# A change to a kernel

A Trainium2 kernel in Tile for eight cores. Each change is traced through the code before it is run; then its result is given, and at the end why.

## The inputs

From the reference program:

~~~python
kernel_name = 'mk_hybrid_d1_jaxref_r8_c690c8'
~~~

The reference program's inputs, by name, type and shape, before any split over the cores:

~~~text
L0_attn_a_x: bfloat16 [1, 1024, 256]
L0_attn_a_Wqkv: bfloat16 [256, 768]
L0_attn_a_Wo: bfloat16 [256, 256]
L0_attn_b_W_c: bfloat16 [256, 64]
L0_attn_b_W_cp: bfloat16 [256, 192]
L0_attn_b_W_qc: bfloat16 [192, 2048]
L0_attn_b_W_qr: bfloat16 [192, 1024]
L0_attn_b_W_kc: bfloat16 [64, 2048]
L0_attn_b_W_kr: bfloat16 [256, 64]
L0_attn_b_W_v: bfloat16 [64, 2048]
L0_attn_b_W_o: bfloat16 [2048, 256]
L0_attn_b_W_idx: bfloat16 [256, 1024]
L0_attn_b_W_gate: bfloat16 [256, 8]
L0_attn_b_W_sq: bfloat16 [128, 128]
L0_attn_b_W_sk: bfloat16 [128, 128]
L0_attn_b_W_sv: bfloat16 [128, 128]
L0_attn_b_W_iout: bfloat16 [128, 256]
L0_ffn_w_fc: bfloat16 [1024, 256]
L0_ffn_w_proj: bfloat16 [256, 1024]
~~~

## The kernel

This version passes the check below.

~~~python
import math
import numpy as np
from concourse import bass, mybir
from concourse.kernels.custom_comms.mesh import tile_mesh_einops_device
A = mybir.AluOpType
F = mybir.ActivationFunctionType
X = mybir.AxisListType.X
bf = mybir.dt.bfloat16
f32 = mybir.dt.float32
CORES = ("core_a", "core_b", "hbm")
GROUPS = [list(range(8))]
NEG = -1.0e30
QB, QEPS = 128.0, 1e-6
def input_shard_spec():
    c = CORES
    return {
        "L0_attn_a_x": (None, c, None),
        "L0_attn_b_W_qc": (None, c),
        "L0_attn_b_W_qr": (None, c),
        "L0_attn_b_W_kc": (None, c),
        "L0_attn_b_W_v": (None, c),
        "L0_attn_b_W_o": (c, None),
        "L0_attn_b_W_idx": (None, c),
        "L0_ffn_w_fc": (c, None),
        "L0_ffn_w_proj": (None, c),
    }
def _rope_tables():
    inv = 1.0 / 10000.0 ** (np.arange(0, 64, 2)[:32].astype(np.float32) / 64)
    fr = np.outer(np.arange(1024, dtype=np.float32), inv)
    cos, sin = np.cos(fr).T, np.sin(fr).T
    c2 = np.concatenate([cos, cos], 0)
    s2 = np.concatenate([-sin, sin], 0)
    t = np.concatenate([c2, s2], 1)
    return np.concatenate([t, t], 0).astype(np.float32)
ET = mybir.EngineType
def kernel(tc, ins, outs):
    nc = tc.nc
    out = outs[0]
    from contextlib import ExitStack
    with ExitStack() as ctx:
        cp = ctx.enter_context(tc.sbuf_pool(name="const", bufs=1))
        wp = ctx.enter_context(tc.sbuf_pool(name="work", bufs=3))
        pp = ctx.enter_context(tc.sbuf_pool(name="probs", bufs=4))
        ps_s = ctx.enter_context(tc.psum_pool(name="ps_s", bufs=2))
        ps_t = ctx.enter_context(tc.psum_pool(name="ps_t", bufs=3))
        ps_o = ctx.enter_context(tc.psum_pool(name="ps_o", bufs=1))
        sched = ExitStack()
        ctx.push(sched)
        sched.enter_context(tc.manual_schedule(engines={ET.PE, ET.Activation, ET.DVE, ET.SP, ET.Pool}))
        P = lambda n: ins["L0_attn_b_" + n][:, :]
        def sb(name, shape, dt=bf):
            return cp.tile(shape, dt, name=name)
        def wt(name, shape, dt=bf, tag=None):
            return wp.tile(shape, dt, name=name, tag=tag or name)
        def mbank(name, shape, dt=f32):
            return ps_t.tile(shape, dt, name=name, tag="t")
        def vcopy(o, i):
            nc.vector.tensor_copy(out=o, in_=i)
        def acopy(o, i, scale=1.0):
            nc.scalar.activation(out=o, in_=i, func=F.Copy, scale=scale)
        def mm(o, l, r, start, stop):
            nc.tensor.matmul(o, lhsT=l, rhs=r, start=start, stop=stop)
        x0 = sb("x0", [128, 256])
        nc.sync.dma_start(out=x0[:], in_=ins["L0_attn_a_x"][0])
        eye_d = nc.inline_tensor(np.eye(128, dtype=np.float32), name="eye128")
        idf = sb("idf", [128, 128], f32)
        nc.scalar.dma_start(out=idf[:], in_=eye_d[:])
        pid = nc.sync.partition_id()
        wq = sb("wq", [128, 2, 3, 32])
        wqkv = ins["L0_attn_a_Wqkv"]
        for j in range(3):
            nc.sync.dma_start(
                out=wq[:, :, j, :],
                in_=wqkv[:, bass.ds(pid * 32 + 256 * j, 32)].rearrange("(k p) c -> p k c", p=128))
        wff = sb("wff", [128, 2, 256])
        nc.scalar.dma_start(out=wff[:, 0, :], in_=ins["L0_ffn_w_fc"][:, :])
        nc.scalar.dma_start(out=wff[:, 1, :].rearrange("p (t o) -> p t o", t=2),
                            in_=ins["L0_ffn_w_proj"].rearrange("(t p) o -> p t o", p=128))
        def load(name, shape, src):
            t = sb(name, shape)
            nc.sync.dma_start(out=t[:], in_=src)
            return t
        wqr0 = load("wqr0", [128, 128], P("W_qr")[0:128, :])
        wqr1 = load("wqr1", [64, 128], P("W_qr")[128:192, :])
        wkr = load("wkr", [128, 2, 64], P("W_kr").rearrange("(k p) c -> p k c", p=128))
        wc = load("wc", [128, 2, 64], P("W_c").rearrange("(k p) c -> p k c", p=128))
        wqc0 = load("wqc0", [128, 256], P("W_qc")[0:128, :])
        wqc1 = load("wqc1", [64, 256], P("W_qc")[128:192, :])
        wkc = load("wkc", [64, 256], P("W_kc"))
        wv = load("wv", [64, 256], P("W_v"))
        wcp = load("wcp", [128, 2, 192], P("W_cp").rearrange("(k p) c -> p k c", p=128))
        woa = load("woa", [128, 2, 256], ins["L0_attn_a_Wo"].rearrange("(k p) c -> p k c", p=128))
        wo = load("wo", [128, 2, 256], P("W_o").rearrange("(h p) c -> p h c", p=128))
        wg = load("wg", [128, 2, 8], P("W_gate").rearrange("(k p) c -> p k c", p=128))
        rope_d = nc.inline_tensor(_rope_tables(), name="ropetab")
        rope_v = rope_d.rearrange("p (a t) -> p a t", a=2)
        rto = sb("rto", [128, 2, 128], f32)
        nc.sync.dma_start(out=rto[:], in_=rope_v[:, :, bass.ds(pid * 128, 128)])
        rt = sb("rt", [128, 2, 1024], f32)
        nc.sync.dma_start(out=rt[:], in_=rope_v)
        widx = load("widx", [128, 2, 128], P("W_idx").rearrange("(k p) c -> p k c", p=128))
        wsm = sb("wsm", [128, 4, 128])
        for j, n in enumerate(["W_sq", "W_sk", "W_sv"]):
            nc.sync.dma_start(out=wsm[:, j, :], in_=P(n))
        nc.sync.dma_start(out=wsm[:, 3, :], in_=P("W_iout")[:, 0:128])
        own_d = nc.inline_tensor(np.tile(np.arange(64, dtype=np.float32), (8, 1)), name="ownid")
        own8 = sb("own8", [8, 8], f32)
        nc.sync.dma_start(out=own8[:], in_=own_d[:, bass.ds(pid * 8, 8)])
        tok_d = nc.inline_tensor(np.arange(1, 129, dtype=np.float32).reshape(128, 1), name="tokid")
        tok = sb("tok", [128, 1], f32)
        nc.sync.dma_start(out=tok[:], in_=tok_d[:])
        zero = sb("zero", [128, 512])
        nc.vector.memset(zero[:], 0.0)
        onesf = sb("onesf", [128, 128], f32)
        nc.vector.memset(onesf[:], 1.0)
        mhalf = sb("mhalf", [128, 1], f32)
        nc.vector.memset(mhalf[:], -0.5)
        sgn = sb("sgn", [128, 4], f32)
        nc.vector.memset(sgn[:, 0:2], 1.0)
        nc.vector.memset(sgn[:, 2:4], -1.0)
        onesb = sb("onesb", [128, 128])
        nc.vector.memset(onesb[:], 1.0)
        wqp = sb("wqp", [128, 2, 2, 4, 32])
        nc.vector.memset(wqp[:], 0.0)
        va = sb("va", [128, 8, 2, 17])
        nc.vector.memset(va[:], 1.0)
        kpack = sb("kpack", [128, 322])
        nc.vector.memset(kpack[:, 320:322], 1.0)
        mrow = sb("mrow", [128, 1024])
        nc.gpsimd.memset(mrow[:], 0.0)
        nc.gpsimd.affine_select(out=mrow[:, 896:1024], in_=mrow[:, 896:1024], pattern=[[-1, 128]],
                                compare_op=A.is_ge, fill=NEG, base=0, channel_multiplier=1)
        qz = [sb("qz0", [128, 1024]), sb("qz1", [128, 1024])]
        for t in qz:
            nc.gpsimd.memset(t[:], 0.0)
        kTa = sb("kTa", [128, 1024])
        nc.vector.memset(kTa[64:128, :], 0.0)
        nc.vector.memset(kTa[64:65, :], 1.0)
        idb = sb("idb", [128, 128])
        vcopy(idb[:], idf[:])
        def sbank(name, shape, dt=f32):
            return ps_s.tile(shape, dt, name=name, tag="s")
        def tbank(name, shape, dt=f32):
            return ps_t.tile(shape, dt, name=name, tag="t")
        def warm(n, bank=tbank, cols=512):
            t = bank("warm", [128, cols])
            for _ in range(n):
                mm(t[:], zero[:, 0:128], zero[:, 0:cols], True, True)
        warm(9)
        def meanvar(x_ap, nm):
            st = wt(nm + "s", [128, 6], f32, "bns")
            nc.vector.bn_stats(out=st[:], in_=x_ap)
            mv = wt(nm + "mv", [128, 2], f32, "mv")
            nc.vector.bn_aggr(out=mv[:], in_=st[:])
            return mv
        def rsqrt(v_ap, eps, nm, c=1.0):
            t = wt(nm + "e", [128, 1], f32, "rse")
            nc.vector.tensor_scalar(out=t[:], in0=v_ap, scalar1=c, scalar2=eps, op0=A.mult, op1=A.add)
            r = wt(nm + "r", [128, 1], f32, "rsr")
            nc.gpsimd.tensor_tensor(out=r[:], in0=t[:], in1=mhalf[:], op=A.pow)
            return r
        def transposes(pt, src, n):
            for j in range(n):
                nc.tensor.transpose(pt[:, j, :], in_=src(j), identity=idb[:])
        def gather(dst, src, pat, stream=None):
            tile_mesh_einops_device(tc, dst, src, repeat=pat, replica_groups=GROUPS, stream=stream)
        mv = meanvar(x0[:], "ln0")
        r0 = rsqrt(mv[:, 1:2], 1e-5, "ln0")
        xn = sb("xn", [128, 256])
        nc.vector.tensor_scalar(out=xn[:], in0=x0[:], scalar1=mv[:, 0:1], scalar2=r0[:], op0=A.subtract, op1=A.mult)
        pt = mbank("ptx", [128, 2, 128], bf)
        transposes(pt, lambda j: xn[:, j * 128:(j + 1) * 128], 2)
        xT = sb("xT", [128, 2, 128])
        vcopy(xT[:], pt[:])
        warm(6)
        xTall = sb("xTall", [128, 8, 2, 128])
        gather(xTall[:], xT[:], "R p k t -> S p R k t")
        gsum = sb("gsum", [128, 2], f32)
        for j in range(2):
            junk = wt("gj", [128, 256])
            nc.scalar.activation(out=junk[:], in_=wff[:, j, :], func=F.Abs, accum_out=gsum[:, j:j + 1])
        gsall = sb("gsall", [128, 8, 2], f32)
        gather(gsall[:], gsum[:], "R p k -> S p R k", "b")
        for j in range(2):
            nc.vector.tensor_scalar_mul(
                out=wqp[:, :, j, 0:2, 0:16],
                in0=wq[:, :, j, :].rearrange("p k (h c) -> p k h c", h=2), scalar1=0.25 if j == 0 else 1.0)
        gam = sb("gam", [128, 3, 2], f32)
        gfc, gpj = gam[:, 0, 0:1], gam[:, 0, 1:2]
        tlo = sb("tlo", [128, 2, 256]); thi = sb("thi", [128, 2, 256])
        wpk = sb("wpk", [128, 512])
        wall = sb("wall", [128, 8, 512])
        fills = []
        held = []
        def filler(pe=None, post=None):
            fills.append((pe, post))
        def step():
            while held:
                held.pop()()
            if fills:
                pe, post = fills.pop(0)
                if pe:
                    pe()
                if post:
                    held.append(post)
        hold = {}
        def g_pe():
            gst = wt("gst", [128, 2], f32)
            nc.vector.reduce_sum(out=gst[:], in_=gsall[:].rearrange("p r k -> p k r"), axis=X)
            hold["g"] = mbank("pg", [128, 2])
            mm(hold["g"][:], onesf[:], gst[:], True, True)
        def g_post():
            acopy(gam[:, 0, :], hold["g"][:], 1.0 / 262144)
            nc.gpsimd.tensor_scalar(out=gam[:, 1, :], in0=gam[:, 0, :], scalar1=1e-6, scalar2=0.5, op0=A.add, op1=A.mult)
            nc.gpsimd.tensor_scalar(out=gam[:, 2, :], in0=gam[:, 0, :], scalar1=1e-6, scalar2=-0.5, op0=A.add, op1=A.mult)
            for j in range(2):
                nc.gpsimd.tensor_scalar(out=thi[:, j, :], in0=wff[:, j, :], scalar1=gam[:, 1, j:j + 1], scalar2=None, op0=A.is_gt)
                nc.gpsimd.tensor_scalar(out=tlo[:, j, :], in0=wff[:, j, :], scalar1=gam[:, 2, j:j + 1], scalar2=None, op0=A.is_lt)
            nc.gpsimd.tensor_tensor(out=thi[:], in0=thi[:], in1=tlo[:], op=A.subtract)
        def t_pe():
            hold["t"] = mbank("ptw", [128, 4, 128], bf)
            transposes(hold["t"], lambda j: thi[:, j // 2, (j % 2) * 128:(j % 2) * 128 + 128], 4)
        def t_post():
            vcopy(wpk[:], hold["t"][:].rearrange("p a b -> p (a b)"))
            gather(wall[:], wpk[:], "R p c -> S p R c", "b")
        sc = 1.0 / math.sqrt(192.0)
        wqT = sb("wqT", [128, 2, 320])
        R0 = sb("R0", [128, 384]); R1 = sb("R1", [64, 384])
        wcpT0 = sb("wcpT0", [128, 2, 128]); wcpT1 = sb("wcpT1", [64, 2, 128])
        wqa = sb("wqa", [128, 2, 384])
        wka = sb("wka", [128, 2, 4, 64])
        wcd = sb("wcd", [128, 2, 2, 64])
        wvo = sb("wvo", [128, 256])
        wvoall = sb("wvoall", [128, 8, 256])
        def ropecols(a, b, src, nh):
            s = src.rearrange("p (h d two) -> p h two d", h=nh, two=2)
            nc.gpsimd.tensor_copy(out=a.rearrange("p (h two d) -> p h two d", h=nh, two=2), in_=s)
            b = b.rearrange("p (h two d) -> p h two d", h=nh, two=2)
            nc.gpsimd.tensor_copy(out=b[:, :, 0, :], in_=s[:, :, 1, :])
            nc.gpsimd.tensor_copy(out=b[:, :, 1, :], in_=s[:, :, 0, :])
        def f_pool():
            ropecols(R0[:, 128:256], R0[:, 256:384], wqr0[:], 2)
            ropecols(R1[:, 128:256], R1[:, 256:384], wqr1[:], 2)
            for k in range(2):
                ropecols(wka[:, k, 0, :], wka[:, k, 2, :], wkr[:, k, :], 1)
            nc.gpsimd.tensor_copy(out=wka[:, :, 1, :], in_=wka[:, :, 0, :])
            nc.gpsimd.tensor_copy(out=wka[:, :, 3, :], in_=wka[:, :, 2, :])
            for d in range(2):
                nc.gpsimd.tensor_copy(out=wcd[:, :, d, :], in_=wc[:])
            nc.gpsimd.tensor_copy(out=widxf[:], in_=widx[:])
            nc.gpsimd.tensor_tensor(out=wof[:], in0=wo[:, 0, :], in1=wo[:, 1, :], op=A.add)
        def f_wqT():
            pt = hold["wqT"] = tbank("pwt", [128, 2, 320], bf)
            for h in range(2):
                hs = slice(h * 128, h * 128 + 128)
                nc.tensor.transpose(pt[:, h, 0:128], in_=wqc0[:, hs], identity=idb[:])
                nc.tensor.transpose(pt[:, h, 128:192], in_=wqc1[:, hs], identity=idb[0:64, 0:64])
                nc.tensor.transpose(pt[:, h, 192:256], in_=wkc[:, hs], identity=idb[0:64, 0:64])
                nc.tensor.transpose(pt[:, h, 256:320], in_=wv[:, hs], identity=idb[0:64, 0:64])
        def f_R():
            pr = hold["R"] = tbank("pr", [128, 256])
            for h in range(2):
                o = (1 - h) * 64
                mm(pr[:, o:o + 64], wqT[:, h, 0:128], wqT[:, h, 192:256], True, True)
                mm(pr[0:64, 128 + o:192 + o], wqT[:, h, 128:192], wqT[:, h, 192:256], True, True)
        def f_R_post():
            acopy(R0[:, 0:128], hold["R"][:, 0:128])
            acopy(R1[:, 0:128], hold["R"][0:64, 128:256])
        def f_cpT():
            pt = hold["cp"] = tbank("pcp", [128, 2, 2, 128], bf)
            for k in range(2):
                nc.tensor.transpose(pt[:, 0, k, :], in_=wcp[:, k, 0:128], identity=idb[:])
                nc.tensor.transpose(pt[0:64, 1, k, :], in_=wcp[:, k, 128:192], identity=idb[:])
        def f_cpT_post():
            acopy(wcpT0[:], hold["cp"][:, 0])
            acopy(wcpT1[:], hold["cp"][0:64, 1])
        def f_wqa(k):
            pr = hold["qa"] = mbank("pr2", [128, 384])
            mm(pr[:], wcpT0[:, k, :], R0[:], True, False)
            mm(pr[:], wcpT1[:, k, :], R1[:], False, True)
        def f_wvo():
            pr = hold["vo"] = mbank("pr3", [128, 256])
            for h in range(2):
                mm(pr[h * 64:h * 64 + 64, :], wqT[:, h, 256:320], wo[:, h, :], True, True)
        wsT = sb("wsT", [128, 3, 128])
        BT = sb("BT", [128, 128], f32)
        GT = sb("GT", [128, 128], f32)
        GW = sb("GW", [128, 256], f32)
        widxf = sb("widxf", [128, 2, 128], f32)
        wof = sb("wof", [128, 256], f32)
        widxT = sb("widxT", [128, 2, 128], f32)
        WB = sb("WB", [128, 2, 128], f32)
        def f_sp0():
            hold["s0"] = tbank("psw", [128, 5, 128], bf)
            transposes(hold["s0"], lambda j: wsm[:, j, :] if j < 3 else widx[:, j - 3, :], 5)
        def f_sp0_post():
            acopy(wsT[:], hold["s0"][:, 0:3, :])
            acopy(widxT[:], hold["s0"][:, 3:5, :])
        def f_wb():
            hold["wb"] = tbank("pwb", [128, 2, 128])
            for k in range(2):
                mm(hold["wb"][:, k, :], widxT[:, k, :], BT[:], True, True)
        def f_sp1():
            pr = hold["s1"] = mbank("psb", [128, 256])
            mm(pr[:, 0:128], wsT[:, 1, :], wsT[:, 0, :], True, True)
            mm(pr[:, 128:256], wsm[:, 3, :], wsT[:, 2, :], True, True)
        def f_sp1_post():
            acopy(BT[:], hold["s1"][:, 0:128], 1.0 / math.sqrt(128.0))
            acopy(GT[:], hold["s1"][:, 128:256], 0.125)
        def f_sp2():
            hold["s2"] = mbank("psg", [128, 256])
            mm(hold["s2"][:], GT[:], wof[:], True, True)
        def attention(order, qn, kn, kblk, dv, vaug, orow, post, mode, augq=None):
            units = [(t, h) for t in order for h in range(2)]
            n = len(units)
            S, SM, NM, PR, PT, PS = {}, {}, {}, {}, {}, {}
            ND = {}
            po = {}
            later = None
            def e_s(i):
                t, h = units[i]
                S[i] = ps_s.tile([128, 1024], f32, name="s", tag="s")
                nk = (t + 1) * 128
                for c in range(0, nk, 512):
                    w = min(512, nk - c)
                    mm(S[i][:, c:c + w], qn(t, h), kn(h, c // 512, w), True, True)
            def e_max(i):
                t, h = units[i]
                nk = (t + 1) * 128
                if mode(t, h) == "T":
                    SM[i] = wt("smb", [128, 1024], bf)
                    NM[i] = wt("nmb", [128, 1], bf)
                else:
                    SM[i] = wt("sm", [128, 1024], f32)
                    NM[i] = wt("nm", [128, 1], f32)
                nc.vector.tensor_tensor_reduce(out=SM[i][:, 0:nk], in0=S.pop(i)[:, 0:nk], in1=mrow[:, 1024 - nk:],
                                               scale=-1.0, scalar=-NEG, op0=A.add, op1=A.min, accum_out=NM[i][:])
                if augq is None and i >= 4 and mode(t, h) == "T":
                    ND[i] = wt("ndb", [128, 128], bf)
                    nc.gpsimd.tensor_tensor(out=ND[i][:], in0=mrow[:, 896:1024], in1=NM[i][:].to_broadcast([128, 128]),
                                            op=A.add)
            def e_aug(i):
                t, h = units[i]
                if augq is None or t < 4:
                    return
                pa = mbank("pa", [1, 128])
                mm(pa[:], NM[i][:], idb[:], True, True)
                acopy(augq(t, h), pa[:])
            def e_st(i, b):
                t, h = units[i]
                if mode(t, h) != "T" or b > t:
                    return
                w = min(4, t + 1 - b)
                p = ps_t.tile([128, 4, 128], f32, name="st", tag="t")
                aug = augq is not None and t >= 4
                nd = i in ND and b + w == t + 1
                m = 0 if aug else w - nd
                if m:
                    nc.tensor.matmul(p[:, 0:m, :], lhsT=NM[i][:].to_broadcast([128, 128]),
                                     rhs=idb[:].unsqueeze(1).to_broadcast([128, m, 128]), start=True, stop=False,
                                     skip_group_check=True)
                for kb in range(b, b + w):
                    nc.tensor.matmul(p[:, kb - b, :], lhsT=kblk(kb, h), rhs=qn(t, h), start=m == 0 and kb == b,
                                     stop=(kb == b + w - 1 and kb != t), skip_group_check=True)
                if b + w == t + 1:
                    nc.tensor.matmul(p[:, t - b, :], lhsT=ND[i][:] if nd else mrow[:, 896:1024], rhs=idb[:], start=False,
                                     stop=True, skip_group_check=True)
                PT.setdefault(i, []).append(p)
            def e_exp(i):
                t, h = units[i]
                if mode(t, h) == "T":
                    return
                nk = (t + 1) * 128
                PR[i] = wt("pr_", [128, 1024])
                nc.scalar.activation(out=PR[i][:, 0:nk], in_=SM.pop(i)[:, 0:nk], func=F.Exp, bias=NM.pop(i)[:], scale=-1.0)
            def e_t(i):
                t, h = units[i]
                if mode(t, h) == "T":
                    PS[i] = pp.tile([128, 8, 128], bf, name="pT", tag="pT")
                    for b, p in zip(range(0, t + 1, 4), PT.pop(i)):
                        w = min(4, t + 1 - b)
                        nc.scalar.activation(out=PS[i][:, b:b + w, :], in_=p[:, 0:w, :], func=F.Exp)
                    return
                PT[i] = ps_t.tile([128, 8, 128], bf, name="pt", tag="t")
                p = PR.pop(i)
                transposes(PT[i], lambda j: p[:, j * 128:(j + 1) * 128], t + 1)
            def e_ev(i):
                t, h = units[i]
                if mode(t, h) == "T":
                    return
                PS[i] = pp.tile([128, 8, 128], bf, name="pT", tag="pT")
                (acopy if mode(t, h) == "A" else vcopy)(PS[i][:, 0:t + 1, :], PT.pop(i)[:, 0:t + 1, :])
            def e_pv(i):
                t, h = units[i]
                if h == 0:
                    po[t] = (ps_s if t == order[-1] else ps_o).tile([128, 2, dv + 1], f32, name="po",
                                                                    tag="s" if t == order[-1] else "o")
                p = PS.pop(i)
                for kb in range(t + 1):
                    mm(po[t][:, h, :], p[:, kb, :], vaug(kb, h), kb == 0, kb == t)
            def e_norm(i):
                t, h = units[i]
                if h == 0:
                    return
                rc = wt("rc", [128, 2, 1], f32)
                nc.vector.reciprocal(out=rc[:], in_=po[t][:, :, dv:dv + 1])
                nc.vector.tensor_tensor(out=orow(t), in0=po.pop(t)[:, :, 0:dv], in1=rc[:].to_broadcast([128, 2, dv]),
                                        op=A.mult)
                if later is None:
                    post(t)
                else:
                    later.append(t)
            stages = [(e_s, 0), (e_t, 3), (e_ev, 4), (lambda i: e_st(i, 0), 2), (e_exp, 2), (lambda i: e_st(i, 4), 2),
                      (e_pv, 5), (e_max, 1), (e_norm, 6)]
            if augq is not None:
                stages = [(e_s, 0), (e_t, 4), (e_aug, 2), (lambda i: e_st(i, 0), 3), (lambda i: e_st(i, 4), 3),
                          (e_pv, 6), (e_max, 1), (e_norm, 7)]
            st = lambda i: (e_st(i, 0), e_st(i, 4))
            for i in range(n + 1):
                while augq is not None and held:
                    held.pop()()
                for f, lag in stages:
                    if 0 <= i - lag < n:
                        f(i - lag)
                step()
            if augq is None:
                e_t(n - 2)
            else:
                st(n - 2)
                e_t(n - 3)
                e_pv(n - 5)
            st(n - 1)
            if augq is not None:
                e_t(n - 2)
            later = []
            e_norm(n - 5)
            e_pv(n - 4)
            step()
            e_t(n - 1)
            e_pv(n - 3)
            e_norm(n - 3)
            post(later.pop(0))
            e_pv(n - 2)
            e_pv(n - 1)
            step()
            e_norm(n - 1)
            warm(1, sbank)
            post(later.pop(0))
            warm(1, sbank)
            post(later.pop(0))
        def proj(half):
            cs = slice(half * 512, half * 512 + 512)
            p = {}
            for j in (1, 0):
                p[j] = (ps_t if half else ps_s).tile([128, 512], f32, name="pq", tag="t" if half else "s")
                for k in range(2):
                    mm(p[j][:], wqp[:, k, j].rearrange("p a b -> p (a b)"), xTall[:, half * 4:half * 4 + 4, k, :], k == 0, k == 1)
            (acopy if half else vcopy)(kTa[0:64, cs], p[1][0:64, :])
            acopy(qz[0][0:32, cs], p[0][0:32, :])
            (acopy if half else vcopy)(qz[1][32:64, cs], p[0][32:64, :])
        pvh = {}
        def v_half(b):
            def pe():
                pv = pvh[b] = mbank("pv", [128, 4, 32])
                for t in range(4):
                    for k in range(2):
                        mm(pv[:, t, :], xTall[:, b + t, k, :], wq[:, k, 2, :], k == 0, k == 1)
            def post():
                acopy(va[:, b:b + 4, :, 0:16], pvh[b][:].rearrange("p t (h c) -> p t h c", h=2))
            filler(pe, post)
        oa = sb("oa", [128, 8, 32])
        proj(0)
        proj(1)
        filler()
        filler()
        v_half(0)
        v_half(4)
        filler(g_pe, g_post)
        filler(None, f_pool)
        for _ in range(7):
            filler()
        filler(t_pe, t_post)
        ORDER = [1, 3, 5, 7, 6, 4, 2, 0]
        attention(ORDER,
                  lambda t, h: qz[h][:, t * 128:t * 128 + 128],
                  lambda h, c, w: kTa[:, c * 512:c * 512 + w],
                  lambda kb, h: kTa[:, kb * 128:kb * 128 + 128],
                  16, lambda kb, h: va[:, kb, h, :],
                  lambda t: oa[:, t, :].rearrange("p (h c) -> p h c", h=2), lambda t: None,
                  lambda t, h: "T", lambda t, h: qz[h][64:65, t * 128:t * 128 + 128])
        while fills or held:
            step()
        warm(3)
        nc.scalar.preload_act_table(F.Gelu)
        sched.close()
        ctx.enter_context(tc.manual_schedule(engines={ET.PE, ET.Activation, ET.DVE, ET.SP}))
        oaall = sb("oaall", [128, 8, 32])
        tile_mesh_einops_device(tc, oaall[:], oa[:], rearrange="R p S c -> S p R c", replica_groups=GROUPS)
        oT = sb("oT", [128, 2, 128])
        oa2 = oaall[:].rearrange("p r c -> p (r c)")
        pt = sbank("pto", [128, 2, 128], bf)
        transposes(pt, lambda j: oa2[:, j * 128:(j + 1) * 128], 2)
        vcopy(oT[:], pt[:])
        px = sbank("px", [128, 256])
        for k in range(2):
            mm(px[:], oT[:, k, :], woa[:, k, :], k == 0, k == 1)
        x1 = sb("x1", [128, 256], f32)
        CL = (QB - QEPS) / QB
        def ffn(px, res, x, dst, nm, before, after):
            ex0 = wt(nm + "ex0", [128, 2], f32, "ex0")
            nc.vector.tensor_tensor_reduce(out=x[:], in0=px, in1=res, scale=1.0, scalar=NEG, op0=A.add, op1=A.max,
                                           accum_out=ex0[:, 0:1])
            st = wt(nm + "s", [128, 6], f32, "bns")
            nc.vector.bn_stats(out=st[:], in_=x[:])
            jk0 = wt(nm + "jk0", [128, 256], bf, "jk0")
            nc.vector.tensor_scalar(out=jk0[:], in0=x[:], scalar1=-1.0, scalar2=None, op0=A.mult, op1=A.max,
                                    accum_out=ex0[:, 1:2])
            mv = wt(nm + "mv", [128, 2], f32, "mv")
            nc.vector.bn_aggr(out=mv[:], in_=st[:])
            sg0 = wt(nm + "sg0", [128, 2], f32, "sg0")
            nc.vector.tensor_scalar(out=sg0[:], in0=sgn[:, 1:3], scalar1=mv[:, 0:1], scalar2=-1.0, op0=A.mult, op1=A.mult)
            r12 = rsqrt(mv[:, 1:2], 1e-11, nm + "1", c=1.0 + 1e-6)
            am = wt(nm + "am", [128, 1], f32, "am")
            nc.vector.tensor_tensor_reduce(out=sg0[:], in0=sg0[:], in1=ex0[:], scale=1.0, scalar=0.0, op0=A.add, op1=A.max,
                                           accum_out=am[:])
            s1 = wt(nm + "s1", [128, 1], f32, "s1")
            nc.gpsimd.tensor_tensor(out=s1[:], in0=r12[:], in1=gfc, op=A.mult)
            nc.gpsimd.tensor_tensor(out=s1[:], in0=s1[:], in1=am[:], op=A.mult)
            qa = wt(nm + "qa", [128, 1], f32, "qa")
            nc.vector.reciprocal(out=qa[:], in_=am[:])
            y = wt(nm + "y", [128, 256], bf, "y")
            nc.vector.tensor_scalar(out=y[:], in0=x[:], scalar1=mv[:, 0:1], scalar2=qa[:], op0=A.subtract, op1=A.mult)
            before()
            def clip(o, i):
                nc.vector.tensor_scalar(out=o, in0=i, scalar1=-CL, scalar2=CL, op0=A.max, op1=A.min)
            pt = sbank("pty", [128, 2, 128], bf)
            transposes(pt, lambda j: y[:, j * 128:(j + 1) * 128], 2)
            yT = wt(nm + "yT", [128, 2, 128], bf, "yT")
            clip(yT[:], pt[:])
            gl = wt(nm + "g", [128, 1024], bf, "gl")
            gs = wt(nm + "gs", [128, 2], f32, "gsum")
            ex = wt(nm + "ex", [128, 4], f32, "ex")
            jk = wt(nm + "jk", [128, 1024], bf, "jk")
            nm2 = wt(nm + "m2", [128, 1], f32, "m2")
            for n in range(2):
                ns = slice(n * 512, n * 512 + 512)
                ph = ps_s.tile([128, 512], f32, name=nm + "h", tag="s")
                for k in range(2):
                    mm(ph[:], yT[:, k, :], wall[:, 4 * n:4 * n + 4, k * 128:k * 128 + 128], k == 0, k == 1)
                nc.scalar.activation(out=gl[:, ns], in_=ph[:], func=F.Gelu, scale=s1[:], accum_out=gs[:, n:n + 1])
                nc.vector.tensor_scalar(out=jk[:, ns], in0=gl[:, ns], scalar1=1.0, scalar2=None, op0=A.mult, op1=A.max,
                                        accum_out=ex[:, n:n + 1])
                if n == 1:
                    nc.vector.tensor_scalar(out=nm2[:], in0=gs[:, 0:1], scalar1=gs[:, 1:2], scalar2=-1.0 / 1024,
                                            op0=A.add, op1=A.mult)
                nc.vector.tensor_scalar(out=jk[:, ns], in0=gl[:, ns], scalar1=-1.0, scalar2=None, op0=A.mult, op1=A.max,
                                        accum_out=ex[:, 2 + n:3 + n])
            sq = wt(nm + "sq", [128, 1], f32, "sq")
            jk2 = wt(nm + "jk2", [128, 1024], bf, "jk2")
            nc.scalar.activation(out=jk2[:], in_=gl[:], func=F.Square, bias=nm2[:], accum_out=sq[:])
            after()
            sg = wt(nm + "sg", [128, 4], f32, "sg")
            nc.vector.tensor_scalar(out=sg[:], in0=sgn[:], scalar1=nm2[:], scalar2=None, op0=A.mult)
            am2 = wt(nm + "am2", [128, 1], f32, "am2")
            nc.vector.tensor_tensor_reduce(out=sg[:], in0=sg[:], in1=ex[:], scale=1.0, scalar=0.0, op0=A.add, op1=A.max,
                                           accum_out=am2[:])
            qa2 = wt(nm + "qa2", [128, 1], f32, "qa2")
            nc.vector.reciprocal(out=qa2[:], in_=am2[:])
            y2 = wt(nm + "y2", [128, 1024], bf, "y2")
            y2T = wt(nm + "y2T", [128, 8, 128], bf, "y2T")
            pj = ps_o.tile([128, 256], f32, name=nm + "pj", tag="o")
            pts = []
            for g in range(2):
                nc.vector.tensor_scalar(out=y2[:, g * 512:g * 512 + 512], in0=gl[:, g * 512:g * 512 + 512], scalar1=nm2[:],
                                        scalar2=qa2[:], op0=A.add, op1=A.mult)
                pt = sbank(nm + "pt", [128, 4, 128], bf)
                transposes(pt, lambda j: y2[:, (4 * g + j) * 128:(4 * g + j + 1) * 128], 4)
                pts.append(pt)
            s2 = wt(nm + "s2", [128, 1], f32, "s2")
            nc.gpsimd.tensor_scalar(out=s2[:], in0=sq[:], scalar1=1.0 / 1024, scalar2=1e-6, op0=A.mult, op1=A.add)
            nc.gpsimd.tensor_tensor(out=s2[:], in0=s2[:], in1=mhalf[:], op=A.pow)
            nc.gpsimd.tensor_tensor(out=s2[:], in0=s2[:], in1=gpj, op=A.mult)
            nc.gpsimd.tensor_tensor(out=s2[:], in0=s2[:], in1=am2[:], op=A.mult)
            for g in range(2):
                clip(y2T[:, 4 * g:4 * g + 4, :], pts[g][:])
                for k in range(4 * g, 4 * g + 4):
                    mm(pj[:], y2T[:, k, :], wall[:, k, 256:512], k == 0, k == 7)
            nc.vector.scalar_tensor_tensor(out=dst[:], in0=pj[:], scalar=s2[:], in1=x[:], op0=A.mult, op1=A.add)
        x2 = sb("x2", [128, 256], f32)
        def before1():
            f_cpT()
            f_wqT()
            f_cpT_post()
            acopy(wqT[:], hold["wqT"][:])
            warm(4, sbank)
        def after1():
            nc.scalar.preload_act_table(F.Exp)
            warm(4, sbank)
            f_R()
            f_sp0()
            f_wvo()
            warm(2, sbank)
            f_R_post()
            f_sp0_post()
            acopy(wvo[:], hold["vo"][:])
        ffn(px[:], x0[:], x1, x2, "f1", before1, after1)
        gather(wvoall[:], wvo[:], "R p c -> S p R c", "b")
        for h in range(2):
            f_wqa(h)
            acopy(wqa[:, h, :], hold["qa"][:], sc)
        f_sp1()
        f_sp1_post()
        warm(5, sbank)
        mv = meanvar(x2[:], "ln3")
        r3 = rsqrt(mv[:, 1:2], 1e-5, "ln3")
        x3h = sb("x3h", [128, 256])
        nc.vector.tensor_scalar(out=x3h[:], in0=x2[:], scalar1=mv[:, 0:1], scalar2=r3[:], op0=A.subtract, op1=A.mult)
        pt = sbank("ptx3", [128, 2, 128], bf)
        transposes(pt, lambda j: x3h[:, j * 128:(j + 1) * 128], 2)
        x3T = sb("x3T", [128, 2, 128])
        vcopy(x3T[:], pt[:])
        x3all = sb("x3all", [128, 8, 2, 128])
        gather(x3all[:], x3T[:], "R p k t -> S p R k t")
        pk = ps_s.tile([128, 512], f32, name="pk", tag="s")
        for j, w in enumerate((wka[:, :, 0:2, :], wka[:, :, 2:4, :], wcd[:])):
            w = w.rearrange("p k d c -> p k (d c)")
            for k in range(2):
                mm(pk[:, j * 128:j * 128 + 128], w[:, k, :], x3T[:, k, :], k == 0, k == 1)
        for k in range(2):
            mm(pk[:, 384:448], x3T[:, k, :], wc[:, k, :], k == 0, k == 1)
        t1 = wt("t1k", [128, 128], f32)
        nc.vector.tensor_tensor(out=t1[:], in0=pk[:, 0:128], in1=rto[:, 0, :], op=A.mult)
        t2 = wt("t2k", [128, 128], f32)
        nc.vector.tensor_tensor(out=t2[:], in0=pk[:, 128:256], in1=rto[:, 1, :], op=A.mult)
        nc.vector.tensor_tensor(out=kpack[0:64, 0:128], in0=t1[0:64, :], in1=t2[0:64, :], op=A.add)
        nc.vector.tensor_tensor(out=kpack[64:128, 128:256], in0=t1[64:128, :], in1=t2[64:128, :], op=A.add)
        acopy(kpack[64:128, 0:128], pk[64:128, 256:384])
        acopy(kpack[0:64, 128:256], pk[0:64, 256:384])
        acopy(kpack[:, 256:320], pk[:, 384:448])
        kall = sb("kall", [128, 8, 322])
        gather(kall[:], kpack[:], "R p f -> S p R f", "b")
        x3f = sb("x3f", [128, 256], f32)
        nc.vector.tensor_scalar(out=x3f[:], in0=x2[:], scalar1=mv[:, 0:1], scalar2=r3[:], op0=A.subtract, op1=A.mult)
        x3l = sb("x3l", [128, 256])
        nc.vector.tensor_tensor(out=x3l[:], in0=x3f[:], in1=x3h[:], op=A.subtract)
        f_sp2()
        f_wb()
        acopy(GW[:], hold["s2"][:])
        acopy(WB[:], hold["wb"][:])
        warm(2, sbank)
        pt = mbank("ptl", [128, 2, 128], bf)
        transposes(pt, lambda j: x3l[:, j * 128:(j + 1) * 128], 2)
        x3lT = sb("x3lT", [128, 2, 128])
        acopy(x3lT[:], pt[:])
        qT = [sb("qT0", [128, 1024]), sb("qT1", [128, 1024])]
        pqa = ps_s.tile([128, 2, 512], f32, name="pqa", tag="s")
        pqs = {(0, j): pqa[:, j, :] for j in range(2)}
        pqs[0, 2] = tbank("pq", [128, 512])[:]
        def q_pe(half, j):
            if half:
                pqs[half, j] = tbank("pq", [128, 512])[:]
            o = (128, 256, 0)[j]
            for k in range(2):
                mm(pqs[half, j], wqa[:, k, o:o + 128], x3all[:, half * 4:half * 4 + 4, k, :], k == 0, k == 1)
        qt = {}
        def q_mul(half, j, lo=0, hi=512):
            if (half, j) not in qt:
                qt[half, j] = wt("t%d" % (j + 1), [128, 512], bf)
            o = half * 512
            nc.vector.tensor_tensor(out=qt[half, j][:, lo:hi], in0=pqs[half, j][:, lo:hi], in1=rt[:, j, o + lo:o + hi], op=A.mult)
        def q_add(half, h, lo=0, hi=512):
            r = slice(h * 64, h * 64 + 64)
            o = half * 512
            (nc.gpsimd if h and o + lo else nc.vector).tensor_tensor(out=qT[h][r, o + lo:o + hi], in0=qt[half, 0][r, lo:hi], in1=qt[half, 1][r, lo:hi], op=A.add)
        def q_lat(half, lo=0, hi=512):
            for h in range(2):
                r = slice(64 - h * 64, 128 - h * 64)
                acopy(qT[h][r, half * 512 + lo:half * 512 + hi], pqs[half, 2][r, lo:hi])
        for j in range(3):
            q_pe(0, j)
        pg = mbank("pgate", [8, 128])
        for i, src in enumerate((x3T, x3lT)):
            for k in range(2):
                mm(pg[:], wg[:, k, :], src[:, k, :], i == 0 and k == 0, i == 1 and k == 1)
        gown = sb("gown", [8, 128], f32)
        warm(1, lambda name, shape: ps_o.tile(shape, f32, name=name, tag="o"))
        q_lat(0, 0, 256)
        acopy(gown[:], pg[:])
        q_lat(0, 256, 512)
        for j in range(2):
            q_mul(0, j, 0, 256)
        for h in range(2):
            q_add(0, h, 0, 256)
        for j in range(2):
            q_mul(0, j, 256, 512)
        topl = sb("topl", [8, 8], f32)
        cand = sb("cand", [8, 8, 8], f32)
        lix = sb("lix", [8, 8], mybir.dt.uint32)
        def s0():
            nc.vector.max(out=topl[:], in_=gown[:])
            gather(cand[:], topl[:], "R p t -> S p R t", "b")
        cand2 = cand[:].rearrange("p r t -> p (r t)")
        lif = sb("lif", [8, 8], f32)
        top = sb("top", [8, 8], f32)
        tix = sb("tix", [8, 8], mybir.dt.uint32)
        hit = sb("hit", [8, 8, 8], f32)
        slot = sb("slot", [8, 8], f32)
        dg = sb("dg", [8, 8, 8], f32)
        oh = sb("oh", [128, 64], f32)
        selp = sb("selp", [128, 8, 2, 8], f32)
        selall = sb("selall", [128, 8, 2, 8], f32)
        selx = sb("selx", [128, 2, 8], f32)
        selsu = sb("selsu", [128, 2, 8], f32)
        sel, su = selsu[:, 0, :], selsu[:, 1, :]
        smx = sb("smx", [8, 1], f32)
        sp = sb("sp", [8, 8], f32)
        sl = sb("sl", [8, 1], f32)
        zz = sb("zz", [128, 8], f32)
        zs = sb("zs", [128, 1], f32)
        iosum = sb("iosum", [128, 2], f32)
        dio = sb("dio", [128, 2, 128])
        def s1():
            nc.vector.max(out=top[:], in_=cand2)
            nc.vector.max_index(out=lix[:], in_max=topl[:], in_values=gown[:])
            nc.vector.max_index(out=tix[:], in_max=top[:], in_values=cand2)
        def s2():
            nc.vector.tensor_tensor(out=hit[:], in0=tix[:].unsqueeze(2).to_broadcast([8, 8, 8]),
                                    in1=own8[:].unsqueeze(1).to_broadcast([8, 8, 8]), op=A.is_equal)
            nc.vector.tensor_scalar_add(out=lif[:], in0=lix[:], scalar1=1.0)
            nc.gpsimd.tensor_tensor(out=hit[:], in0=hit[:], in1=lif[:].unsqueeze(1).to_broadcast([8, 8, 8]), op=A.mult)
        def s3():
            nc.vector.reduce_sum(out=slot[:], in_=hit[:], axis=X)
            nc.gpsimd.tensor_tensor(out=dg[:], in0=slot[:].unsqueeze(1).to_broadcast([8, 8, 8]),
                                    in1=idf[0:8, 0:8].unsqueeze(2).to_broadcast([8, 8, 8]), op=A.mult)
        def s5():
            hold["x"] = mbank("pix", [128, 64])
            mm(hold["x"][:], onesf[0:8, :], dg[:].rearrange("p a b -> p (a b)"), True, True)
        def s5p():
            nc.vector.tensor_scalar(out=oh[:], in0=hold["x"][:], scalar1=tok[:], scalar2=None, op0=A.is_equal)
        def s6():
            hold["l"] = mbank("psl", [128, 128])
            for k in range(2):
                mm(hold["l"][:, k * 64:k * 64 + 64], x3f[:, k * 128:k * 128 + 128], oh[:], True, True)
        def s6p():
            acopy(selp[:].rearrange("p s k i -> p k s i"), hold["l"][:].rearrange("p (k s i) -> p k s i", k=2, s=8))
            tile_mesh_einops_device(tc, selall[:], selp[:], rearrange="R p S k i -> S p R k i", replica_groups=GROUPS,
                                    stream="b")
        def s7():
            nc.vector.reduce_sum(out=selx[:], in_=selall[:].rearrange("p r k i -> p k i r"), axis=X)
        def s8():
            hold["i"] = mbank("pi", [128, 2, 8])
            for j, w in enumerate((widxf, WB)):
                for k in range(2):
                    mm(hold["i"][:, j, :], w[:, k, :], selx[:, k, :], k == 0, k == 1)
        def s10():
            hold["S"] = mbank("pS", [8, 8])
            mm(hold["S"][:], sel, su, True, True)
        def s10p():
            nc.vector.reduce_max(out=smx[:], in_=hold["S"][:], axis=X, negate=True)
            nc.scalar.activation(out=sp[:], in_=hold["S"][:], func=F.Exp, bias=smx[:], accum_out=sl[:])
        def s11():
            nc.vector.reciprocal(out=sl[:], in_=sl[:])
        def s12():
            hold["w"] = mbank("pw", [128, 8])
            mm(hold["w"][:], sl[:].to_broadcast([8, 128]), sp[:], True, True)
        def s12p():
            nc.vector.tensor_tensor(out=zz[:], in0=hold["w"][:], in1=sel, op=A.mult)
            nc.vector.reduce_sum(out=zs[:], in_=zz[:], axis=X)
        def s13():
            hold["io"] = mbank("pio", [128, 2])
            for k in range(2):
                mm(hold["io"][:, k:k + 1], GW[:, k * 128:k * 128 + 128], zs[:], True, True)
        def s13p():
            vcopy(obT[:, :, 64:66], hold["io"][:].unsqueeze(1).to_broadcast([128, 8, 2]))
        def s14():
            nc.vector.reduce_sum(out=iosum[:], in_=oball[:, :, 64:66].rearrange("p r c -> p c r"), axis=X)
            for j in range(2):
                nc.vector.tensor_scalar(out=dio[:, j, :], in0=idb[:], scalar1=iosum[:, j:j + 1], scalar2=None, op0=A.mult)
        qa32 = sb("qa32", [128, 512], f32)
        def q_mul_pool():
            qt[1, 0] = wt("t1", [128, 512], bf)
            acopy(qa32[:], pqs[1, 0])
            nc.gpsimd.tensor_tensor(out=qt[1, 0][:], in0=qa32[:], in1=rt[:, 0, 512:1024], op=A.mult)
        filler(lambda: (q_pe(1, 0), q_add(0, 0, 256, 512), q_add(0, 1, 256, 512)), lambda: (s0(), q_mul_pool()))
        filler(lambda: q_pe(1, 1), lambda: q_mul(1, 1))
        filler(lambda: q_pe(1, 2), lambda: (q_lat(1), q_add(1, 0), q_add(1, 1), s1(), s2()))
        gap = (None, None)
        for pe, post in (gap, (s3, None), (s5, s5p), gap, (s6, s6p), gap, gap, (s7, None),
                         (s8, lambda: vcopy(selsu[:], hold["i"][:])), gap, gap,
                         (s10, lambda: (s10p(), s11())), gap, (s12, s12p), gap, (s13, s13p)):
            filler(pe, post)
        ob = sb("ob", [128, 8, 128])
        obT = sb("obT", [128, 8, 66], f32)
        obTb = obT[:].bitcast(bf)
        group = []
        def post(t):
            group.append(t)
            if len(group) == 2 or t in (0, 2):
                ts = sorted(group)
                group.clear()
                while held:
                    held.pop()()
                pt = mbank("pob", [128, len(ts), 128], bf)
                transposes(pt, lambda j: ob[:, ts[j], :], len(ts))
                acopy(obTb[:, ts[0]:ts[-1] + 1:2, 0:128], pt[:])
        KT = [kall[:, :, 0:128], kall[:, :, 128:256]]
        attention(ORDER, lambda t, h: qT[h][:, t * 128:t * 128 + 128],
                  lambda h, c, w: KT[h][:, c * 4:c * 4 + w // 128, :],
                  lambda kb, h: KT[h][:, kb, :],
                  64, lambda kb, h: kall[:, kb, 256:321],
                  lambda t: ob[:, t, :].rearrange("p (h c) -> p h c", h=2), post, lambda t, h: "V" if t == 6 else "T")
        while fills or held:
            step()
        oball = sb("oball", [128, 8, 66], f32)
        tile_mesh_einops_device(tc, oball[:], obT[:], rearrange="R p S t -> S p R t", replica_groups=GROUPS)
        nc.scalar.preload_act_table(F.Gelu)
        warm(5)
        px = sbank("px3", [128, 256])
        oballb = oball[:].bitcast(bf)
        for r in range(8):
            nc.tensor.matmul(px[:], lhsT=oballb[:, r, 0:128], rhs=wvoall[:, r, :], start=(r == 0), stop=False,
                             skip_group_check=True)
        s14()
        for j in range(2):
            nc.tensor.matmul(px[:, j * 128:j * 128 + 128], lhsT=onesb[:], rhs=dio[:, j, :], start=False, stop=(j == 1),
                             skip_group_check=True)
        x3 = sb("x3", [128, 256], f32)
        x4 = sb("x4", [128, 256])
        ffn(px[:], x2[:], x3, x4, "f2", lambda: warm(10), lambda: warm(10, sbank))
        fin = sb("fin", [128, 8, 256])
        ov = out[0].rearrange("(r p) f -> p r f", p=128)
        for i, eng in enumerate((nc.sync, nc.scalar)):
            ps = slice(i * 64, i * 64 + 64)
            gather(fin[ps], x4[ps], "R p c -> S p R c", "b" if i else None)
            eng.dma_start(out=ov[ps], in_=fin[ps])
~~~

## The check

Each version is built for the chip and then run in the instruction-level simulator with its race detector on. The run must end, and the outputs must be finite and agree with the reference within bounds. A version can fail by a data race, a semaphore race, a deadlock, NaN or inf, wrong values, a read of memory that it has not written, or a refusal by the build. The simulator fills memory that was never written with NaN and refuses most reads of bytes that still belong to an earlier tile. Tile gives a tile its slot at its first write; tiles of one tag take their slots in the order in which the code first writes them, while other ready work may be reordered; a deadlock over slots is found when the kernel is built.

## Change 1, to the kernel above

~~~diff
--- before.py
+++ after.py
@@ -808,7 +808,7 @@
                   lambda h, c, w: KT[h][:, c * 4:c * 4 + w // 128, :],
                   lambda kb, h: KT[h][:, kb, :],
                   64, lambda kb, h: kall[:, kb, 256:321],
-                  lambda t: ob[:, t, :].rearrange("p (h c) -> p h c", h=2), post, lambda t, h: "V" if t == 6 else "T")
+                  lambda t: ob[:, t, :].rearrange("p (h c) -> p h c", h=2), post, lambda t, h: ("V" if t in (4, 6) else "A" if t == 7 else "T") if h else "T")
         while fills or held:
             step()
         oball = sb("oball", [128, 8, 66], f32)
~~~

### Trace

1. The diff has one hunk, the `mode` lambda of the second `attention` call. Before, t=6 was "V" for both heads. Now h=0 is always "T"; for h=1, t=4 and t=6 are "V", t=7 is "A" and the rest "T". Touched: PSUM tag "t" (3 banks), tags "sm", "nm", "pr_", "smb", "nmb", "ndb" (3 slots each), "pT" (4 slots), and the ACT, DVE and PE order.

2. `units` follows ORDER [1,3,5,7,6,4,2,0] with h inside, so n=16. Unit 7 is (7,1), 8 is (6,0), 9 is (6,1), 10 is (4,0), 11 is (4,1). Non-T units were 8 and 9; now they are 7 ("A"), 9 and 11 ("V"). The first call's lambda still returns "T" everywhere, and every call passes `mode(t, h)`, so the signature fits.

3. Does each non-T unit finish its chain? `(e_t, 3), (e_ev, 4), (e_exp, 2), (e_pv, 5)`: unit 7 does max at trip 8, exp at 9, transposes at 10, copy at 11, PV at 12. Unit 11 does max at 12, exp at 13, transposes at 14, `e_ev` at 15, PV at 16. Apart from `e_norm(n - 5)`, the tail handles only units 12 to 15, all T, so no `e_ev` is skipped. `e_norm(n - 5)` is unit 11, after its PV.

4. Shapes and operands: unit 7 has nk=1024; `PR` is [128,1024], and `PT` [128,8,128] bf16 is 2048 bytes, exactly one bank. `acopy` reads bf16 PSUM on ScalarE into SBUF; the Trainium skill's PSUM page allows ScalarE reads of any dtype at element alignment. For t=4, nk=640 and `mrow[:, 1024 - nk:]` is 640 wide. Only the first t+1 blocks are written, and only those are read.

5. Unit 8 is now T with t=6. b=0 gives w=4, nd false, m=4. b=4 gives w=3, `nd` true as 7==t+1, m=2. The seed has start=True, clearing the bank's bits; block 2's first matmul has start=False on clear bits and overwrites, then ND adds on. That is the form of t=5 (m=1) and t=7 (m=3). `ND[8]` exists since 8>=4.

6. Tag "t": could more than three tiles be live with no way forward?
   - Trip 8: psl, st6 twice = 3; the step runs s6p, leaving 2.
   - Trip 9: `e_t(6)` leaves 0; unit 7 takes none; pob comes and goes in `post(3)`.
   - Trip 10: pt7, st8 twice = 3.
   - Trip 11: `e_t(8)` and `e_ev(7)` leave 0; s8 takes "pi".
   - Trip 12: pi, pt9, st10 first = 3, then `e_st(10, 4)` wants a fourth.

7. Does trip 12 deadlock? PE stalls on st10's second tile until pi is released by `vcopy(selsu[:], hold["i"][:])` on DVE at that trip's step. Before it DVE has `e_max(11)`, whose S[11] PE wrote at trip 11; "sm" and "nm" are on their third user (7, 9, 11), so slots are free. Nothing there needs the stalled matmul, so DVE reaches the vcopy and PE resumes. The earlier mode met the same shortage.

8. Later trips: at 13 `e_t(10)` and `e_ev(9)` leave 0, then pob for t=5,7. At 14 pt11, st12 and pS make 3. At 15 st12 and pt11 go, st13 comes; s10p frees pS. At 16 st13 goes, st14 and pw make 2. In the tail `e_t(14)` precedes st15, and s12p frees pw. No further shortage.

9. Tag "o" has one slot: at trip 13 `e_pv(8)` needs `e_norm(7)`, later in the same trip but on DVE. DVE first runs `e_ev(9)` (pt9 from PE at trip 12) and `e_max(12)` (S[12], trip 12). PV(7) preceded it on PE. At trip 15 `e_pv(10)` needs `e_norm(9)`, behind `e_ev(11)` (pt11, trip 14) and `e_max(14)`. Both are free to run.

10. Tag "pT": trip 11 first writes PS[8], then PS[7], with PS[6] live: 3 of 4. Trip 13 holds 8, 10, 9; trip 15 holds 10, 12, 11. Lookups are by unit number, so the swapped order mixes nothing.

11. Values: T subtracts a bf16 row maximum, V and A an fp32 one. Each head carries its own ones column (`kall[:, kb, 256:321]`) and divides by its own sum, so mixing modes cancels out. No new tag is introduced, so SBUF does not grow.

12. The riskiest access is the trip 12 slot for st10's second tile among pi and pt9; the selsu vcopy, reachable on DVE, closes it. No fault was found; the forecast is a pass.

Verdict before the run: it passes the check (chance of passing: 92 in 100).

### Result

The version passed the check.

## Why change 1 passed

A near version deadlocked:

~~~text
concourse.bass_interp.DeadlockException: Deadlock detected!
Tile pob_1391 (needed by I-1392, InstMatmult from kernel.py::164) is waiting for a slot of tag 't' of pool 'ps_t' (bufs=3); all of that tag's slots are held by pt_1360, st_1366, st_1372.
If the tiles on a line above must be live at the same time, raise bufs= for their tag or give some of them another tag.
Core 0, ins I-1393, InstMatmult from kernel.py::164 deadlocked waiting for instruction I-1392, InstMatmult from kernel.py::164 to start in instruction I-1393
Core 0, ins I-1394, InstActivation from kernel.py::60 deadlocked waiting for instruction I-1393, InstMatmult from kernel.py::164 to complete in instruction I-1394
[cut]
~~~

From that version to this one:

~~~diff
--- before.py
+++ after.py
@@ -809,5 +809,5 @@
                   lambda kb, h: KT[h][:, kb, :],
                   64, lambda kb, h: kall[:, kb, 256:321],
-                  lambda t: ob[:, t, :].rearrange("p (h c) -> p h c", h=2), post, lambda t, h: "V" if t in (4, 6) and not h else "T")
+                  lambda t: ob[:, t, :].rearrange("p (h c) -> p h c", h=2), post, lambda t, h: ("V" if t in (4, 6) else "A" if t == 7 else "T") if h else "T")
         while fills or held:
             step()
~~~

Tag "t" has three banks, and the tight place is trip 13, where `e_norm(7)` calls `post(7)` and transposes into pob.

In this version `if h else "T"` makes (4,0) "T" and (4,1) "V". At trip 13, `e_t(10)` and `e_ev(9)` come earlier and empty st10 and pt9. `if mode(t, h) != "T" or b > t: return` stops `e_st(11, …)`, so pob finds room.

The near version has V at (6,0) and (4,0). At trip 13 `e_t(10)` writes pt10, and T unit (4,1) writes two st11 tiles (four blocks, then one). These fit the message's pt_1360, st_1366 and st_1372.

The st tiles leave by `e_t(11)` on ACT, behind pob's `acopy`. pt10 leaves by `e_ev(10)` on DVE. That copy likely cannot start either: `e_t(11)` precedes it in trip 14, so PS[11] must be first written before PS[10] under tag "pT". The cut message does not show this link. Of the deciding rules, bank count and first-write order within a tag come from the message and the check's statement, and the fixed order on ACT comes from the kernel's `tc.manual_schedule`.

The other shortage, st10's second tile at trip 12 beside pi and pt9, clears by the selsu `vcopy` on DVE.

On a chip. No chip run of this version is shown, and a pass in the simulator leaves that open.

The trace in hindsight. The forecast was right. Step 8 decided it: "then pob for t=5,7" after trip 13 is emptied, with unit 11 taking no st tiles. One clause of step 11 is false: `kall[:, kb, 256:321]` does not depend on h, so both heads read the same ones column; only the sum, kept per head in `po[t][:, h, :]`, is a head's own, and the conclusion stands. Recounted: trip 10 has pt7 and two st8 tiles; trip 12 wants a fourth bank; trip 14 has pt11, st12 and pS. Step 12 ranks the trip 12 shortage as riskiest; the near run points instead at pob one trip later. Step 10 counts "pT" slots and the swapped order, but does not ask whether an earlier first write on ACT could hold back a DVE copy. Here it does not at trip 13, since st10 precedes `e_t(10)` without needing pob. The pass settles the slot doubts of steps 6 to 10 for the build.

To carry over. When a change moves which pipelined unit uses a transposing mode, count the shared PSUM tag at each trip that also writes an extra tile such as pob, and where the tag is full check that a release can run ahead of that tile's reader, including first-write order in the destination's tag.
